# A change to a kernel

A Trainium2 kernel in raw Bass. Each change is traced through the code before it is run; then its result is given, and at the end why.

## The kernel

This version passes the check below. Parts that the changes do not touch are left out, as marked.

~~~python
from contextlib import ExitStack
import concourse.bass as bass
from concourse import mybir
F32 = mybir.dt.float32
F16 = mybir.dt.float16
BF16 = mybir.dt.bfloat16
I16 = mybir.dt.int16
I32 = mybir.dt.int32
ALU = mybir.AluOpType
ACT = mybir.ActivationFunctionType
AXIS = mybir.AxisListType
P = 128
# ... lines 13 to 22 left out
    def wait_ge(self, sem, value):
        if value > self.seen.get(sem, 0):
            self.eng.wait_ge(sem, value)
            self.seen[sem] = value
# ... lines 27 to 45 left out
def decoder_kernel(nc, x, skip, ctx_in, w_qkv, w_proj, k_turned, w_gate, w_up, w_down,
                   gate_scale, up_scale, down_scale, x1_dram, wq8_dram, out):
    V, S, G, T, Y = nc.vector, nc.scalar, nc.gpsimd, nc.tensor, nc.sync
    B, N, C = x.shape
    HEADS, D = 16, C // 16
    CB = C // P
    NT = N // P
    M_HEADS, M_POS = k_turned.shape[0], N // k_turned.shape[0]
    INNER = w_gate.shape[1]
    IB = INNER // P
    SCORE_SCALE = float(D) ** -0.5
    PAIRS = HEADS // 2
    HALVES = 2
    H_HEADS = HEADS // HALVES
    HP = PAIRS // HALVES
# ... lines 61 to 64 left out
    PIECE = 768
    PIECES = 2 * CB * INNER // PIECE
    NX, NPACK, NP = 8, 3, 3
    HIGH_ON_ACT = (1, 2, 3, 4, 5, 6, 7)
    with ExitStack() as ctx:
# ... lines 70 to 83 left out
        wmax = sb(ctx, "wmax", [P, 2, PIECES // 2], F32)
# ... lines 85 to 122 left out
        fw_pow = [q(f"fw_pow{i}", [P, PIECE], F32) for i in range(2)]
# ... lines 124 to 126 left out
        blockmax = [q(f"blockmax{i}", [P, PAIRS, 6], F32) for i in range(2)]
# ... lines 128 to 160 left out
        planes = q("planes", [P, 2, L], I16)
        vT = q("vT", [P, LB, MT], F32)
        kv_skip = q("kv_skip", [P, LB * B, M_POS], F32)
        g_skip = q("g_skip", [P, LB * B], F32)
        c_skip = q("c_skip", [P, LB, MT], F32)
        kv_all = [q(f"kv{i}", [P, LB, B, M_POS, M_POS], F32) for i in range(2)]
        kv = [kv_all[i // LB][:, i % LB] for i in range(2 * LB)]
        kv_sum = q("kv_sum", [P, B, M_POS, M_POS], F32)
        kv12 = q("kv12", [P, B, M_POS, M_POS], F32)
        shared = [q(f"shared{i}", [P, HALF], F32) for i in range(6)]
        toep_own = q("toep_own", [P, 3, P], F32)
        z = q("z", [P, HB, M_POS, M_POS], F32)
        oT = [q(f"oT{i}", [P, LB, MT], F32) for i in range(2)]
        fn = [q(f"fn{i}", [P, C], F32) for i in range(2)]
        fnh = q("fnh", [P, GROUP, C], F16)
        fnl = q("fnl", [P, GROUP, C], F16)
        fT = q("fT", [P, CB, 2, GN], F16)
        sil = [q(f"sil{i}", [P, GN], F32) for i in range(2)]
        fu = [q(f"fu{i}", [P, GN], F32) for i in range(2)]
        fuH = q("fuH", [P, IB, GN], F16)
        fuL = [q(f"fuL{i}", [P, GN], F16) for i in range(IB - 4)]
        with ExitStack() as down_prep:
            d_raw = [sb(down_prep, f"d_raw{i}", [P, C], F32) for i in range(2)]
            d_pow = [sb(down_prep, f"d_pow{i}", [P, C], F32) for i in range(2)]
        fuL += [q(f"fuL{i}", [P, GN], F16) for i in range(IB - 4, IB)]
        yo = [q(f"yo{i}", [P, C], F32) for i in range(2)]
        x1_head = x1_dram.rearrange("(b h i) c -> h b i c", h=M_HEADS, i=M_POS)
        out_head = out.rearrange("b (h i) c -> h b i c", h=M_HEADS)
        ctx_head = ctx_in.rearrange("b (h i) c -> h b i c", h=M_HEADS)
        const_done = signal("const_done")
        C_IDENT, C_BASE, C_MASKS, C_PART1, C_ONCE = 2, 8, 13, 17, 22
        tables_in = signal("tables_in")
        x_in, x1_out, x1_last = signals("x_in", 4), signals("x1_out", NX), signals("x1_last", NT)
        wraw_in = signals("wraw_in", 4)
        vec_step, act_step, pool_step = signal("vec_step"), signal("act_step"), signal("pool_step")
        stats_done, var_done, shift_done, xn_done = signal("stats"), signal("var"), signal("shift"), signal("xn")
        xmax_done, c_done, inv_done = signal("xmax"), signal("c"), signal("inv")
        xround_done, diag_done = signal("xround"), signal("diag")
        cbc_pe, cbc_done, xqT_pe, xqT_done = signal("cbc_pe"), signal("cbc"), signal("xqT_pe"), signal("xqT")
        wsum_dve, wsum_act, wtot_pe, wscale_done = signal("wsum_dve"), signal("wsum_act"), signal("wtot_pe"), signal("wscale")
        tern_dve, tern_act, wtr_pe = signal("tern_dve"), signal("tern_act"), signal("wtr_pe")
        wT_act, wT_dve = signal("wT_act"), signal("wT_dve")
        tab_pe, tab_done = signal("tab_pe"), signal("tab")
        qk_pe, qk_scaled, qk_high, qk_low = signal("qk_pe"), signal("qk_scaled"), signal("qk_high"), signal("qk_low")
        first_low = signal("first_low")
        packed = signals("packed", NPACK)
        v_pe, v_high, v_low = signal("v_pe"), signal("v_high"), signal("v_low")
        s_pe, max_done = signal("s_pe"), signal("max")
        negmax_done, mT_pe, mT_high, mT_low = signal("negmax"), signal("mT_pe"), signal("mT_high"), signal("mT_low")
        st_pe, exp_done = signal("st_pe"), signal("exp")
        high_act, high_dve, low_done = signal("p_high_act"), signal("p_high_dve"), signal("p_low")
        pv_pe, pv_out = signal("pv_pe"), signal("pv_out")
        o_mult, omax_done, ostep_done, oscale_done = signal("o_mult"), signal("omax"), signal("ostep"), signal("oscale")
        o_sum, o_round, c2_done = signal("o_sum"), signal("o_round"), signal("c2")
        oqT_pe, oqT_done = signal("oqT_pe"), signal("oqT")
        proj_pe, x1_done = signal("proj_pe"), signal("x1")
        fw_in, fw_stored = signals("fw_in", 2), signal("fw_stored")
        fw_mask, fw_pow_done, fw_scaled, fw_added, fw_taken = (signal("fw_mask"), signal("fw_pow"), signal("fw_scaled"),
                                                               signal("fw_added"), signal("fw_taken"))
        m_xin, m_cin, m_tin = signals("m_xin", GROUP), signal("m_cin"), signal("m_tin")
        m_xrows = signals("m_xrows", 2)
        m_toep, m_var, m_rstd, m_shift, m_v = (signal("m_toep"), signal("m_var"), signal("m_rstd"),
                                               signal("m_shift"), signal("m_v"))
        m_split, m_turned, m_ojoin, m_xsum = signal("m_split"), signal("m_turned"), signal("m_ojoin"), signal("m_xsum")
        m_ctr, m_cT, m_vtr, m_vT = signal("m_ctr"), signal("m_cT"), signal("m_vtr"), signal("m_vT")
        m_kvk, m_g, m_ck, m_oc = signal("m_kvk"), signal("m_g"), signal("m_ck"), signal("m_oc")
        m_kv, m_kvp, m_kvs = signal("m_kv"), signal("m_kvp"), signal("m_kvs")
        m_own, m_sh, m_shc = signal("m_own"), signal("m_sh"), signal("m_shc")
        m_y, m_zm, m_z, m_o, m_x2 = signal("m_y"), signal("m_zm"), signal("m_z"), signal("m_o"), signal("m_x2")
        gate_up_in = signal("gate_up_in")
        d_in = signals("d_in", 2)
        d_pow_done, d_added, d_taken = signal("d_pow"), signal("d_added"), signal("d_taken")
        mx_done, mall_done, bound_done = signal("mx"), signal("mall"), signal("bound")
        f_var, f_rstd, f_shift, f_n, f_nh, f_nl = (signal("f_var"), signal("f_rstd"), signal("f_shift"),
                                                   signal("f_n"), signal("f_nh"), signal("f_nl"))
        f_turned = signal("f_turned")
        f_tr, f_T, f_gu, f_silu, f_fuse = signal("f_tr"), signal("f_T"), signal("f_gu"), signal("f_silu"), signal("f_fuse")
        f_fh, f_fl, f_down, f_y, f_out = signal("f_fh"), signal("f_fl"), signal("f_down"), signal("f_y"), signal("f_out")
        f_stored = signals("f_stored", 2)
        PROB = HP + 2
# ... lines 241 to 247 stand in the diff
        NEXT_TURN_AT, NEXT_COPY_AT, NEXT_OUT_AT = (5, 6), (6, 7), 7
        def out_count(b, t):
# ... lines 250 to 256 stand in the diff
        def pair(t, lag):
            n = t - lag
            return n if 0 <= n < B * PAIRS else None
        def batches(t, begin, steps, first=0):
            for b in range(first, B):
                k = t - begin - b * PAIRS
# ... lines 263 to 269 stand in the diff
            at = (FIRST_V_SPLIT_AT if split else FIRST_V_AT) if b == 0 else (V_SPLIT_AT if split else V_AT)
            return at.index(k) if k in at else None
        def halves(t):
            for use in range(max(0, t // HP - 2), t // HP + 1):
# ... lines 274 to 284 stand in the diff
            if p in HIGH_ON_ACT:
                return high_act, b * len(HIGH_ON_ACT) + HIGH_ON_ACT.index(p) + 1
            other = [i for i in range(PAIRS) if i not in HIGH_ON_ACT]
            return high_dve, b * len(other) + other.index(p) + 1
        W_ORDER = (1, 0, 2, 3)
        def wT_by_act(i, ob):
            return i == 0 or (i >= 2 and ob % 2 == 0)
        def wT_copies(i, ob, by_act):
            done = W_ORDER[:W_ORDER.index(i)]
            return (sum(wT_by_act(j, o) == by_act for j in done for o in range(WB))
                    + sum(wT_by_act(i, o) == by_act for o in range(ob + 1)))
        def w_turned(i, ob):
            return WB * W_ORDER.index(i) + ob + 1
        def low_made(n):
            on_dve = len(FIRST_LOW_ON_DVE)
            if n in FIRST_LOW_ON_DVE:
                return first_low, FIRST_LOW_ON_DVE.index(n) + 1
            return qk_low, n + 1 - (on_dve if n >= 4 else 0)
        def turning(t):
            for i, at in ((2, V_WEIGHTS_AT), (3, PROJ_WEIGHTS_AT)):
                if t in at:
                    yield i, range(2 * at.index(t), 2 * at.index(t) + 2)
        def wT_ready(w, i):
            w.wait_ge(wT_act, wT_copies(i, WB - 1, True))
            w.wait_ge(wT_dve, wT_copies(i, WB - 1, False))
        def qk_groups(s):
            return s % 2, 2 * (s // 2)
        def wait_packed(w, b):
            w.wait_ge(packed[b % NPACK], 16 * 4 * R * (b // NPACK + 1))
        def projected(w):
            w.wait_ge(xqT_pe, 2 * B)
            w.wait_ge(cbc_pe, B)
            w.wait_ge(qk_scaled, 4 * B)
            w.wait_ge(qk_high, 4 * B)
            w.wait_ge(*low_made(4 * B - 1))
            w.wait_ge(v_pe, 2 * B)
            for b in range(B - NPACK, B):
                wait_packed(w, b)
        def scored(w):
            projected(w)
            w.wait_ge(s_pe, B * PAIRS)
            w.wait_ge(st_pe, B * PAIRS)
        def x1_stored_but_two(w):
            for b in range(B - NX, B - 2):
                w.wait_ge(x1_out[b % NX], 16 * (b // NX + 1))
        def x1_stored(w, t):
            x1_stored_but_two(w)
            w.wait_ge(x1_last[t], 32)
        def part1_done(w):
            for t in range(NT):
                x1_stored(w, t)
            for h in range(2):
                w.wait_ge(m_xrows[h], 32)
            w.wait_ge(fw_stored, 16 * PIECES)
            w.wait_ge(fw_pow_done, PIECES)
            w.wait_ge(fw_taken, PIECES)
        HEAD_STEPS = 2 * LB
        GROUP_STEPS = GROUP * HEAD_STEPS
        NORM_STEPS, UNITS, UNIT_STEPS = 7, 2 * IB + 2 * GROUP, 2 * IB + 2 * GROUP + 3
        GROUP_NORM_AT = GROUP_STEPS + 2
        UNIT_AT = GROUP_NORM_AT + NORM_STEPS
        MIX_STEPS = M_HEADS * HEAD_STEPS
        ALL_STEPS = UNIT_AT + (GROUPS - 1) * GROUP_STEPS + UNIT_STEPS
        DOWN_ORDER = [(t, half) for j in range(0, GROUP, 2) for half in range(2) for t in (j, j + 1)]
        DOWN_END = [2 * IB + DOWN_ORDER.index((t, 1)) for t in range(GROUP)]
        PREPARE_STEPS = 9
        SHARED_FROM, SHARED_STEPS, SHARED_ROWS = GROUP + 1, 6, (0, 2, 1, 3)
        def row_bank(n):
            if n < 2 * LB * GROUP:
                return (y_bank + gu_tiles + [shared_bank])[n % 6]
            return y_bank[n % 2]
        def n_shared(h, s):
            return SHARED_STEPS * (h - SHARED_FROM) + s + 1
        def row_of(h, s):
            return SHARED_ROWS[s // 2]
        SCALE_DOWN_AT = 20
        def groups(g, begin, steps):
            for gi in range(GROUPS):
                k = g - begin - gi * GROUP_STEPS
                if 0 <= k < steps:
# ... lines 365 to 400 left out
        def tensor_program(tensor):
# ... lines 402 to 454 left out
            def row_max(n):
                b, p = divmod(n, PAIRS)
# ... lines 457 to 474 left out
            def probabilities(n):
                b, p = divmod(n, PAIRS)
# ... lines 477 to 495 left out
            def weigh(n):
                b, p = divmod(n, PAIRS)
# ... lines 498 to 547 left out
            for t in STEPS:
# ... lines 549 to 557 left out
                for b, k in batches(t, FINISH, 14):
# ... lines 559 to 583 left out
                for b, k in batches(t, NORM_AT, LOAD_AHEAD + 11, 2):
                    for j in range(2):
                        if k == LOAD_AHEAD + X_TURN_AT[j]:
                            turn_xq(b, j)
                    if k == LOAD_AHEAD + 9:
# ... lines 589 to 593 left out
            w.wait_ge(max_done, B * PAIRS)
# ... lines 595 to 707 left out
        def vector_program(vector):
# ... lines 709 to 776 left out
            def split_v(b, t):
# ... lines 778 to 781 left out
                if b >= 3:
                    w.wait_ge(pv_pe, PAIRS * (b - 2))
# ... lines 784 to 789 left out
            def take_max(n):
                b, p = divmod(n, PAIRS)
# ... lines 792 to 806 left out
                nt, bank = nmT[use % 2], misc1.of["mT", use]
                w.wait_ge(mT_high, use + 1)
                V.tensor_tensor(nt[32:64, :], bank[0:32, 0:N], nt[0:32, :], ALU.subtract).then_inc(mT_low, 1)
            def high_part(n):
                w.wait_ge(exp_done, n + 1)
                if n >= NP:
                    w.wait_ge(pv_pe, n - NP + 1)
                V.tensor_copy(pH[n % NP][:], pT[n % NP][:]).then_inc(high_dve, 1)
            def finish(b, k):
                osmall = osmalls[b % 2]
                am, step, inv, c2 = (osmall[:, NT * j:NT * (j + 1)] for j in range(4))
                rl = osmall[:, 4 * NT:4 * NT + NT * HEADS].rearrange("p (t h) -> p t h", t=NT)
                if k == 0:
                    w.wait_ge(pv_out, PAIRS * (b + 1))
                    raw = oraw[b % 2]
                    V.reciprocal(rl, raw[:, :, :, D])
                    chain.step(V.tensor_tensor(raw[:, 0, :, 0:D], raw[:, 0, :, 0:D], raw[:, 0, :, VW:VW + D], ALU.add))
                elif k == 1:
                    chain.wait()
                    w.wait_ge(o_sum, b + 1)
                    if b > 0:
                        w.wait_ge(oqT_pe, 2 * b)
                    V.tensor_tensor(o_sb[:, :, 0:C].rearrange("p t (h d) -> p t h d", d=D), oraw[b % 2][:, :, :, 0:D], rl.unsqueeze(3).broadcast_to([P, NT, HEADS, D]),
                                    ALU.mult).then_inc(o_mult, 1)
                elif k == 2:
                    w.wait_ge(o_mult, b + 1)
                    if b >= 2:
                        w.wait_ge(ostep_done, b - 1)
                    V.tensor_reduce(out=am, in_=o_sb[:], op=ALU.max, axis=AXIS.X, apply_absolute_value=True).then_inc(omax_done, 1)
                elif k == 3:
                    w.wait_ge(ostep_done, b + 1)
                    V.reciprocal(inv, step).then_inc(oscale_done, 1)
                for t in range(NT):
                    if k == X1_AT[t] and b < B - 2:
                        w.wait_ge(c2_done, b + 1)
                        add_out(b, t)
            def add_out(b, t):
                xs, c2 = x_sb[b % NX], osmalls[b % 2][:, NT * 3:NT * 4]
                w.wait_ge(proj_pe, out_count(b, t))
                V.scalar_tensor_tensor(out=xs[:, t, :], in0=misc1.of["proj", b, t][:], scalar=c2[:, t:t + 1],
                                       in1=xs[:, t, :], op0=ALU.mult, op1=ALU.add).then_inc(x1_done, 1)
            def finish_last():
                b = B - 1
                osmall, raw = osmalls[b % 2], oraw[b % 2]
                am, step, inv, c2 = (osmall[:, NT * j:NT * (j + 1)] for j in range(4))
                rl = osmall[:, 4 * NT:4 * NT + NT * HEADS].rearrange("p (t h) -> p t h", t=NT)
                w.wait_ge(pv_out, PAIRS * B)
                chain.step(V.reciprocal(rl, raw[:, :, :, D]))
                chain.step(V.tensor_tensor(raw[:, 0, :, 0:D], raw[:, 0, :, 0:D], raw[:, 0, :, VW:VW + D], ALU.add))
                chain.wait()
                w.wait_ge(oqT_pe, 2 * b)
                w.wait_ge(ostep_done, b - 1)
                for t in range(NT):
                    if t == 1:
                        w.wait_ge(o_sum, B)
                    V.tensor_tensor(o_sb[:, t, 0:C].rearrange("p (h d) -> p h d", d=D), raw[:, t, :, 0:D],
                                    rl[:, t, :].unsqueeze(2).broadcast_to([P, HEADS, D]), ALU.mult).then_inc(o_mult, 1)
                    w.wait_ge(o_mult, b + t + 1)
                    V.tensor_reduce(out=am[:, t:t + 1], in_=o_sb[:, t, :], op=ALU.max, axis=AXIS.X,
                                    apply_absolute_value=True).then_inc(omax_done, 1)
                    if t == 0:
                        w.wait_ge(ostep_done, b + 1)
                        V.reciprocal(inv[:, 0:1], step[:, 0:1]).then_inc(oscale_done, 1)
                        w.wait_ge(c2_done, b)
                        add_out(b - 1, 0)
                w.wait_ge(ostep_done, b + 2)
                V.reciprocal(inv[:, 1:2], step[:, 1:2]).then_inc(oscale_done, 1)
                w.wait_ge(c2_done, b + 1)
                add_out(b, 0)
                add_out(b - 1, 1)
            def mask_piece(n):
                wT_ready(w, 3)
                w.wait_ge(fw_in[n % 2], 16 * (n // 2 + 1))
                if n >= 2:
                    w.wait_ge(fw_taken, n - 1)
                V.tensor_scalar(fw_pow[n % 2][:].bitcast(I32), fw_raw[n % 2][:].bitcast(I32), EXPONENT, None,
                                ALU.bitwise_and).then_inc(fw_mask, 1)
            def clamp_piece(n):
                m, at = divmod(n, PIECES // 2)
                w.wait_ge(fw_mask, n + 1)
                V.tensor_scalar(fw_pow[n % 2][:], fw_pow[n % 2][:], FP8_MIN_NORMAL, None, ALU.max, ALU.max,
                                accum_out=wmax[:, m, at:at + 1]).then_inc(fw_pow_done, 1)
            def weight_bound():
                chain.step(V.tensor_reduce(out=mx[:, 0:2], in_=wmax[:], op=ALU.max, axis=AXIS.X))
                w.wait_ge(tab_done, 1)
                chain.wait()
                V.tensor_reduce(out=mx[:, 2:4], in_=cols[:, 0:2 * IB].rearrange("p (m b) -> p m b", m=2), op=ALU.max,
                                axis=AXIS.X, apply_absolute_value=True).then_inc(mx_done, 1)
            stats_in(0)
            w.wait_ge(tab_pe, 1)
            V.tensor_copy(cols[:], misc1.of["tab"][:, 0:2 * IB]).then_inc(tab_done, 1)
            magnitude(0, WB, 0)
            max_in(0)
            magnitude(2, WB // 2, 2)
            scale_in(0)
            weight_scale(4, 3, 0, 0)
            ternary(1)
            chain.step(V.tensor_tensor(ws[:, 4:5], ws[:, 0:1], ws[:, 0:1], ALU.mult))
            chain.wait()
            V.tensor_scalar(ws[:, 4:5], ws[:, 4:5], SCORE_SCALE, None, ALU.mult).then_inc(wscale_done, 1)
            copy_weights(1)
            stats_in(1)
            chain.step(V.tensor_scalar(o_sb[:, :, C], ones[:, 0:NT], ws[:, 1:2], EPS, ALU.mult, ALU.mult))
            for g2 in range(4):
                scale_qk(0, g2)
            for g2 in FIRST_LOW_ON_DVE:
                low_first(g2)
            max_in(1)
            scale_in(1)
            stats_in(2)
            magnitude(3, WB, 4)
            for t in STEPS:
                if (n := pair(t, 1)) is not None:
                    take_max(n)
                for use, k in halves(t):
                    if k == 0:
                        join_max(use)
                for i, blocks in turning(t - 1):
                    copy_weights(i, blocks)
                if t == OUT_SCALE_AT:
                    ternary(2)
                if t == OUT_SCALE_AT + 1:
                    weight_scale(1, 1, 2, 1)
                    w.wait_ge(wscale_done, 3)
                    chain.step(V.tensor_tensor(ws[:, 5:6], ws[:, 0:1], ws[:, 2:3], ALU.mult))
                if (n := pair(t, HIGH)) is not None and n % PAIRS not in HIGH_ON_ACT:
                    high_part(n)
                for b, k in batches(t, FINISH, 14):
                    if b < B - 1:
                        finish(b, k)
                    elif k == 0:
                        finish_last()
                for b, k in project_steps(t):
                    if 1 <= k < 5:
                        scale_qk(b, k - 1)
                    if (i := v_step(b, k, True)) is not None:
                        split_v(b, i)
                for b, k in batches(t, NORM_AT, LOAD_AHEAD + 11, 2):
                    if k == LOAD_AHEAD and b > 2:
                        stats_in(b)
                    elif k == LOAD_AHEAD + 4:
                        max_in(b)
                    elif k == LOAD_AHEAD + 5:
                        scale_in(b)
                for use, k in halves(t):
                    if k == 1:
                        low_max(use)
                if (n := piece(t, MASK_AT)) is not None:
                    mask_piece(n)
                if (n := piece(t, CLAMP_AT)) is not None:
                    clamp_piece(n)
                if t == WEIGHT_BOUND_AT:
                    weight_bound()
            scored(w)
            def prepare(h, k):
                xs, sm = x_grp[h // GROUP % 3][:, h % GROUP, :], mstat[h % 2]
                mean, var, rstd, opposite = (sm[:, 6 + j:7 + j] for j in range(4))
                if k == 0:
                    w.wait_ge(m_xin[h % GROUP], 16 * (h // GROUP + 1))
                    if h < 2:
                        w.wait_ge(m_xrows[h], 32)
                    else:
                        w.wait_ge(m_v, h - 1)
                    chain.step(V.bn_stats(sm[:, 0:6], xs))
                    chain.wait()
                    chain.step(V.bn_aggr(sm[:, 6:8], sm[:, 0:6]))
# ... lines 973 to 1111 left out
        def scalar_program(scalar):
# ... lines 1113 to 1200 left out
            def weighed(n):
                b, p = divmod(n, PAIRS)
# ... lines 1203 to 1251 left out
            def scale_piece(n):
                w.wait_ge(fw_pow_done, n + 1)
# ... lines 1254 to 1295 left out
            for t in STEPS:
# ... lines 1297 to 1305 left out
                if (n := pair(t, HIGH)) is not None and n % PAIRS in HIGH_ON_ACT:
                    high_part(n)
                for b, k in batches(t, FINISH, 14):
# ... lines 1309 to 1315 left out
                for b, k in batches(t, NORM_AT, LOAD_AHEAD + 11, 2):
                    if k == LOAD_AHEAD + 1:
                        moments(b)
                    if k == LOAD_AHEAD + 3:
                        normalise(b)
                    if k == LOAD_AHEAD + 5:
                        step_in(b)
                    for i in range(NT):
                        if k == LOAD_AHEAD + X_ROUND_AT[i]:
                            round_in(b, i)
                    if k == LOAD_AHEAD + 8:
                        diagonal(b)
                    for j in range(2):
                        if k == LOAD_AHEAD + X_COPY_AT[j]:
                            copy_xqT(b, j)
                    if k == LOAD_AHEAD + 10:
# ... lines 1332 to 1335 left out
                if (n := piece(t, FACTOR_AT)) is not None:
# ... lines 1337 to 1465 left out
        def gpsimd_program(gpsimd):
# ... lines 1467 to 1520 left out
            def sum_parts(b):
                raw = oraw[b % 2]
                w.wait_ge(pv_out, PAIRS * (b + 1))
# ... lines 1524 to 1539 left out
            for t in STEPS:
                if (n := pair(t, LOW)) is not None:
                    low_part(n)
                for b, k in batches(t, FINISH, 1):
# ... lines 1544 to 1547 left out
                for b, k in batches(t, NORM_AT, LOAD_AHEAD + 11, 2):
                    if k == LOAD_AHEAD + 2:
                        power_in(b)
                if (n := piece(t, ADD_AT)) is not None:
                    add_piece(n)
                if (n := piece(t, TAKE_AT)) is not None:
# ... lines 1554 to 1687 left out
        def sync_program(sync):
# ... lines 1689 to 1693 left out
            def pack_qk(b):
# ... lines 1695 to 1700 left out
                if b >= NPACK:
                    w.wait_ge(st_pe, PAIRS * (b - NPACK + 1))
# ... lines 1703 to 1714 left out
            def load_piece(n):
                if n >= PIECES:
                    return
                m, at = divmod(n, PIECES // 2)
# ... lines 1719 to 1723 left out
            def store_piece(n):
                m, at = divmod(n, PIECES // 2)
# ... lines 1726 to 1747 left out
            for t in STEPS:
                for b, k in batches(t, FINISH, 14):
# ... lines 1750 to 1754 left out
                for b, k in batches(t, NORM_AT, LOAD_AHEAD + 11, 4):
# ... lines 1756 to 1760 left out
                if (n := piece(t, STORE_AT)) is not None:
# ... lines 1762 to 1881 left out
~~~

## The check

Each version is built for the chip and then run in the instruction-level simulator with its race detector on. The run must end, and the outputs must be finite and agree with the reference within bounds. A version can fail by a data race, a semaphore race, a deadlock, NaN or inf, wrong values, a read of memory that it has not written, or a refusal by the build. The simulator fills memory that was never written with NaN and refuses most reads of bytes that still belong to an earlier tile. The race detector takes semaphore waits and drains, with what follows from them, as order. Queue order serves between TensorE's matmuls and transposes, except in the row-tile case below; on another engine it does not order a compute instruction's write after an earlier compute instruction's read, whatever the distance. It also counts as data races, when nothing orders them, two engines on one PSUM bank and 32-partition quadrant, reads included; two matmuls from different row tiles of one tiling mode into one bank and quadrant; and two Pool instructions in which different Q7 cores both read or both write the same 16 partitions, the cores being counted from each operand's start partition. A wait on an engine's compute instruction covers its earlier compute instructions. Most reads of SBUF or PSUM bytes last written under another tensor's name are refused, padding included.

## Change 1, to the kernel above

~~~diff
--- before.py
+++ after.py
@@ -241,7 +241,7 @@
         EXP, HIGH, LOW, WEIGH, WEIGHED = (PROB + i for i in (1, 2, 3, 4, 5))
         FINISH = WEIGHED + PAIRS
         LOAD_AHEAD = 3
-        NORM_AT, PROJECT_AT = -2 * PAIRS - 8 - LOAD_AHEAD, -PAIRS - 5
+        NORM_AT, PROJECT_AT = -2 * PAIRS - 10 - LOAD_AHEAD, -PAIRS - 7
         PREFETCH_AT, PREFETCHED_AT = B * PAIRS - 2, B * PAIRS + PROB
         STEPS = range(PROJECT_AT, B * PAIRS + FINISH + 5)
         OUT_ROUND_AT, OUT_TURN_AT, OUT_COPY_AT, OUT_AT, X1_AT = (4, 5), (6, 7), (7, 8), (10, 11), (11, 12)
@@ -250,7 +250,7 @@
             return 2 * b + t + 1 if b < B - 2 else 2 * (B - 2) + 2 * t + b - (B - 2) + 1
         X_ROUND_AT, X_TURN_AT, X_COPY_AT = (6, 7), (8, 9), (9, 10)
         V_AT, V_SPLIT_AT = (13, 15), (14, 16)
-        FIRST_V_AT, FIRST_V_SPLIT_AT = (17, 19), (18, 20)
+        FIRST_V_AT, FIRST_V_SPLIT_AT = (18, 19), (19, 20)
         V_WEIGHTS_AT, PROJ_WEIGHTS_AT, LOAD_PIECES_AT = (1, 2), (3, 5), 6
         OUT_SCALE_AT, OUT_SIGN_AT = -1, 1
         FIRST_LOW_ON_DVE = (2, 3)
@@ -263,7 +263,7 @@
                 if 0 <= k < steps:
                     yield b, k
         def project_steps(t):
-            for b, k in batches(t, PROJECT_AT, PAIRS + 13):
+            for b, k in batches(t, PROJECT_AT, PAIRS + 15):
                 if b > 0 or k >= PAIRS:
                     yield b, k
         def v_step(b, k, split):
@@ -274,11 +274,11 @@
                 k = t - (use + 1) * HP
                 if 0 <= k < 4 and use < HALVES * B:
                     yield use, k
-        MASK_AT, CLAMP_AT, FACTOR_AT, ADD_AT, TAKE_AT, STORE_AT = 2, 3, 4, 11, 12, 13
+        MASK_AT, CLAMP_AT, FACTOR_AT, ADD_AT, TAKE_AT, STORE_AT = 8, 9, 10, 17, 18, 19
         WEIGHT_BOUND_AT, REDUCE_AT = (PIECES - 1) * PAIRS + CLAMP_AT + 1, (B - 1) * PAIRS + FINISH + 1
         def piece(t, at):
             n, k = divmod(t - at, PAIRS)
-            return n if k == (0 if n else 6) and 0 <= n < PIECES else None
+            return n if k == 0 and 0 <= n < PIECES else None
         wq8 = wq8_dram.rearrange("m n p c -> m (n p c)").rearrange("m (n p c) -> m n p c", p=P, c=PIECE)
         def high_done(n):
             b, p = divmod(n, PAIRS)
~~~

### Trace

1. Hunks in order.
   - NORM_AT goes from -27 to -29 and PROJECT_AT from -13 to -15 (PAIRS = 8), so STEPS starts at -15. Normalising, qk, pack and V for later batches move two steps earlier. This touches xqT, cbc, qk, packed, v and their PSUM banks.
   - The first batch's V goes from k = 17, 19 to 18, 19, and its splits from 18, 20 to 19, 20.
   - The project window grows from 21 to 23 values of k.
   - The piece stages move by 6 and the special case for piece 0 goes. This touches fw_raw, fw_pow, wmax and wq8_dram.

2. Constants: HP = 4, PROB = 6, EXP 7, HIGH 8, LOW 9, WEIGH 10, WEIGHED 11, FINISH 19. Is any early step cut off? NORM for b = 2 has k = t + 13, so at t = -15 k = -2 and k = 0 comes at t = -13. Before, the loop also began at k = -2. Project for b = 1 has k = t + 7, with k = 0 at t = -7. Batch 0 enters at k = 8, also t = -7. Nothing printed is dropped.

3. Does qk still find its input? The last normalising step shown, LOAD_AHEAD + 10 = 13, falls at 8b - 16. Project k = 0 is at 8b - 15. Both moved by two, so the distance holds for b >= 2.

4. First V: k = 18 gives t = 3, k = 19 gives t = 4 (before: 4 and 6). V_WEIGHTS_AT = (1, 2) is turned on TensorE at 1 and 2, and `turning(t - 1)` copies at 2 and 3. V at t = 3 thus depends on a copy in step 3 of VectorE. Could that copy wait for a TensorE instruction behind V? In step 3 VectorE first runs take_max(2), whose product TensorE issued in step 2; halves(3) is empty; then it copies blocks turned in step 2. No cycle on VectorE. ScalarE's copy lines are left out.

5. Splits of batch 0 come at t = 4, 5. If V(0,1) reuses the bank of V(0,0), it needs split (0,0) in VectorE step 4. Before that split come take_max(3), join_max(0) and copy_weights(3), all fed by TensorE steps up to 3. `batches` yields b = 0 first, so scale_qk(2,2) follows it. First weigh is at t = 10, well after 5. Window: k = 20 < 23, so both splits are reached.

6. Middle V: b >= 1 runs at 8b - 2 and 8b, splits at 8b - 1 and 8b + 1. `w.wait_ge(pv_pe, PAIRS * (b - 2))` covers batch b - 3, whose last weigh is at 8b - 7. The write after read is closed by that line, with no cycle.

7. pack_qk(b) waits `st_pe, PAIRS * (b - NPACK + 1)`, that is st of batch b - 3, issued at 8b - 11. Project starts at 8b - 15, so the sync queue may stall a little sooner. TensorE up to 8b - 11 scores batch b - 2, packed about eight steps earlier, so the stall ends.

8. x ring of NX = 8: the load for b opens at 8b - 29. The last X1_AT for b - 8 is at 8b - 33, and FINISH windows end at 8b - 32. The load still follows the store in queue order of issue; the wait on x1_out itself is in a left-out line.

9. xqT reuse: batch 3 copies at t = 7, 8, and V(0) ends at 4. A ring of two would already have needed V(0) before t = 1 while V stood at 6, so the depth must exceed two if waits are placed as elsewhere. V order stays b0, b0, b1, b1, so v_pe counts keep meaning.

10. Pieces: piece 0 masks at 8 as before; piece 1 at 16, not 10; piece n at 8n + 8. It waits fw_taken >= n - 1, made by piece n - 2 at 8n + 2. Clamp follows mask by semaphore `fw_mask, n + 1`. Piece 0 keeps its times, and load start 6 precedes 8.

11. Last piece: is its store inside STEPS? It sits at 8·PIECES + 11, and STEPS ends below 8B + 24. That needs PIECES <= B + 1; the old version needed B + 2. The shapes are not printed; a period of one piece per batch suggests PIECES near B, leaving room. weight_bound at 8·PIECES + 2 precedes REDUCE_AT = 8B + 12 if they are equal.

12. PREFETCHED_AT = 8B + 6 stood after the last store (8·PIECES + 5) and now stands before it. A wait there on fw_stored or fw_taken would hang. The printed `scored` holds none; only `part1_done` does. The body there is left out.

13. PSUM: V in step 6 mod 8 now meets proj at 5, 6. add_out for the first comes in VectorE step 6, in finish, ahead of project_steps, and of TensorE's work needs only proj from step 5. Bank waits through misc1 are left out, but no printed order makes a cycle.

14. Forecast: a pass. The riskiest new access is V(0,0) at t = 3 reading weights copied in the same step, for which `wT_ready` carries both copy counts, its call being unseen. Remaining risk is a hang from the tail order in step 12 or a bank wait in left-out lines.

Verdict before the run: it passes the check (chance of passing: 75 in 100).

### Result

The version failed with a data race.

~~~text
RaceCondition: Single-core race (core 0)
READ(wmax) without proper synchronization with prior op WRITE(wmax) which is DVE instruction #622, but this READ is only synchronized with DVE instructions through #620.
Prior Instruction I-11367 : DVE TensorScalarPtr wait:S[fw_mask]>=16 out=[dt.float32@fw_pow1_set:[[768, 128], [1, 768]], dt.float32@wmax_set+15:[[16, 128], [1, 1]]] in=[dt.float32@fw_pow1_set:[[768, 128], [1, 768]], 0.015625] op0=AluOpType.max reverse0=False op1=AluOpType.max reverse1=False apply_transpose=False is_tensor_scalar_addr=False is_scalar_tensor_tensor=False is_tensor_tensor_scan=False negate_second_output=False  update:S[fw_pow]++1
Current Instruction I-11368 : DVE TensorReduce out=[dt.float32@mx_set:[[4, 128], [1, 2]]] in=[dt.float32@wmax_set:[[16, 128], [8, 2], [1, 8]]] op=AluOpType.max axis=AxisListType.X  update:S[vec_step]++1
~~~

## Trying a fix

The message pairs two VectorE instructions. I-11367 is the last clamp, `clamp_piece(15)`: it waits `fw_mask` >= 16 and writes `wmax` column 15 through `accum_out`. I-11368 is the first reduction of `weight_bound`, which reads all 16 columns while ordered only through DVE #620; the write is #622. PIECES is 16, so the clamp runs at t = 8 * 15 + 9 = 129 and the bound at 130, still one step apart. `weight_bound` has no wait before that read. At the old 123 and 124, waits of other work between them likely gave the order; the new `CLAMP_AT` = 9 leaves the two instructions adjacent. The read must wait for the clamp's own increment, `fw_pow_done` at PIECES. Waiting there holds wherever the stages sit. `mask_piece` and `clamp_piece` already carry their waits.

~~~diff
--- before.py
+++ after.py
@@ -888,4 +888,5 @@
                                 accum_out=wmax[:, m, at:at + 1]).then_inc(fw_pow_done, 1)
             def weight_bound():
+                w.wait_ge(fw_pow_done, PIECES)
                 chain.step(V.tensor_reduce(out=mx[:, 0:2], in_=wmax[:], op=ALU.max, axis=AXIS.X))
                 w.wait_ge(tab_done, 1)
~~~

Each clamp adds one to `fw_pow_done`, so PIECES is reached only when the 16th has completed, and a wait on it covers the earlier 15. All clamps precede the wait in VectorE's queue, so it cannot close a cycle, and no count changes. The remaining risk is a fault this race hid: `PREFETCHED_AT` now precedes the last store, and its body is left out, as are many bank waits. A pass remains likelier than not. Chance of passing: 77 in 100.

The patched version passed the check.

The run confirms the cause: with `w.wait_ge(fw_pow_done, PIECES)` the check passes, and no second fault shows, including the feared tail hang (not run on a chip). The wait cures the fault, gives up no part of the change and adds no order beyond what the reduce needs. That other work's waits gave the order before rests on left-out lines, and that `join_max(30)` ran in the old step 124 takes B = 16, which is not printed. That clamp and reduce are adjacent agrees with the message, which numbers them I-11367 and I-11368.

## Why change 1 failed

The rule is the checker's: on VectorE only waits and drains, with what follows from them, order a read after a write. Before the change, `take_max` and `join_max(30)` ran in step 124 ahead of the reduce; the join likely waits on `max_done`, set after the clamp.

A chip is likely harmed (not run): the Trainium skill's VectorE page says DRAIN does not make a same-engine read after write safe. The last column could miss from the bound.

The trace in hindsight. Steps 10 and 11 missed it. Step 10 closed the piece chain with "Clamp follows mask by semaphore `fw_mask, n + 1`" and never followed the clamp's other output, `accum_out=wmax[:, m, at:at + 1]`. Step 11 placed the reader, "weight_bound at 8·PIECES + 2 precedes REDUCE_AT", but compared it only with a later step, not with the clamp one step earlier.

The printed body was enough to raise the doubt. Taking the steps mod 4 shows what was lost: 124 falls on a `join_max` step and 130 does not.

Step 14 is false where it puts the remaining risk in the tail order or a bank wait: the fault lay in neither.

To carry over. When a change moves a stage to another step of a software pipeline, list for each moved access the wait or drain that orders it after the conflicting access it must follow, also when both are on one engine other than TensorE, and for every output, `accum_out` included. If that wait belongs to unrelated work in between, check that the work still falls there.
